# A change to a kernel

A Trainium2 kernel in raw Bass. Each change is traced through the code before it is run; then its result is given, and at the end why.

## The inputs

From the reference program:

~~~python
kernel_name = 'mk_flamingo_gated_d1_seqx_r4_ea1c3d'
~~~

The reference program's inputs, by name, type and shape:

~~~text
x: float32 [8, 256, 512]
ctx_2048: float32 [8, 256, 512]
g_xattn: float32 [1]
g_ffn: float32 [1]
L0_ffn_w1: float32 [2048, 512]
L0_ffn_b1: float32 [2048]
L0_ffn_w2: float32 [512, 2048]
L0_ffn_b2: float32 [512]
~~~

## The kernel

This version passes the check below. Parts that the changes do not touch are left out, as marked.

~~~python
from contextlib import ExitStack
import concourse.bass as bass
from concourse import mybir
F32 = mybir.dt.float32
BF16 = mybir.dt.bfloat16
F16 = mybir.dt.float16
ACT = mybir.ActivationFunctionType
ALU = mybir.AluOpType
AX = mybir.AxisListType
P = 128
B, S, D = 8, 256, 512
H, HD = 16, 32
INNER = 2048
NT = S // P
NC = D // P
NI = INNER // P
NN = INNER // 512
PAIRS = H // 2
GROUPS = H // 4
# ... lines 20 to 26 stand in the diff
BIAS = 9
CREDIT = 1
EPS_LN = 1e-5
EPS_RMS = 1e-6
EPS_Q = 1e-5
QMAX = 127.0
ROUND16 = 1536.0
class Batch:
    def __init__(self, n, half, parity):
        self.n, self.half, self.par = n, half, parity
def hold(eng, passed, sem, value):
    eng.wait_ge(sem, value)
    if not isinstance(value, int):
        eng.sem_inc(passed, 1)
class Chain:
    def __init__(self, eng, passed, sem):
        self.passed = passed
        self.eng, self.sem, self.base, self.count = eng, sem, 0, 0
# ... lines 45 to 50 left out
    def hold(self):
        hold(self.eng, self.passed, self.sem, self.base + self.count)
    def link(self, ins):
        self.mark(ins)
        self.hold()
def pipeline(eng, step, chain=None):
    step(Batch(0, 0, 0), attn=True, ffn=False, prep=True)
    rounds = (B - 2) // 2
    before = chain.count if chain else 0
    with eng.Fori(0, rounds) as i:
        if chain:
            chain.base, chain.count = chain.per_round * i + before, 0
        step(Batch(2 * i + 1, i, 1), attn=True, ffn=True, prep=True)
        step(Batch(2 * i + 2, i + 1, 0), attn=True, ffn=True, prep=True)
# ... lines 65 to 68 left out
    step(Batch(B - 1, (B - 1) // 2, 1), attn=True, ffn=True, prep=False)
    step(Batch(B, B // 2, 0), attn=False, ffn=True, prep=False)
def build(nc, x, ctxT, ctx, g_xattn, g_ffn, w1T, b1, w2T, b2, out):
    with ExitStack() as stack:
        def sb(name, shape, dt=F32):
            return stack.enter_context(nc.sbuf_tensor(name, shape, dt))
        def sem(name):
            return stack.enter_context(nc.semaphore(name))
# ... lines 77 to 79 left out
        ones_f = sb("ones_f", [P, P])
# ... lines 81 to 90 left out
        w2_sign = sb("w2_sign", [P, NI, D], F16)
        mag_part = sb("mag_part", [P, 2, 4])
        mag = sb("mag", [P, 2])
# ... lines 94 to 99 left out
        k_stack = [sb(f"k_stack{i}", [P, H, S], F16) for i in range(2)]
        q_stack = [sb(f"q_stack{i}", [P, H, S], F16) for i in range(2)]
# ... lines 102 to 112 left out
        kh = sb("kh", [P, NC, S], F16)
        kl = sb("kl", [P, NC, S], F16)
        qh = sb("qh", [P, NC, S], F16)
        ql = sb("ql", [P, NC, S], F16)
# ... lines 117 to 150 left out
        hT = [sb(f"hT{t}", [P, NI, P], F16) for t in range(NT)]
        y_out = [sb(f"y_out{t}", [P, D]) for t in range(NT)]
        ps_s = [stack.enter_context(nc.psum_tensor(f"ps_s{i}", [P, 2, 512], F32)) for i in range(2)]
        ps_q = [stack.enter_context(nc.psum_tensor(f"ps_q{i}", [P, 2, S], F32)) for i in range(2)]
        ps_f = [stack.enter_context(nc.psum_tensor(f"ps_f{i}", [P, 512], F32)) for i in range(2)]
        maxT_ps = ps_s[1][0:2 * H, 0, CAUSAL:512].bitcast(F16)
        mag_ps = ps_f[0][:, 0:2]
# ... lines 158 to 168 left out
        mag_added = sem("mag_added")
        mag_spread = sem("mag_spread")
        b1_split = sem("b1_split")
        b1_placed = sem("b1_placed")
        scales_made = sem("scales_made")
        b2_done = sem("b2_done")
        x_loaded = [sem(f"x_loaded{i}") for i in range(2)]
# ... lines 176 to 183 stand in the diff
        rstd_ready = sem("rstd_ready")
        xn_ready = sem("xn_ready")
        q_turned = sem("q_turned")
        qh_ready = sem("qh_ready")
        ql_ready = sem("ql_ready")
        k_amax_ready = sem("k_amax_ready")
        k_top_ready = sem("k_top_ready")
        k_scale_ready = sem("k_scale_ready")
        kh_ready = sem("kh_ready")
        kl_ready = sem("kl_ready")
        scores_ready = sem("scores_ready")
        scores_used = sem("scores_used")
# ... lines 196 to 198 left out
        shifted_ready = sem("shifted_ready")
# ... lines 200 to 202 left out
        oT_ready = sem("oT_ready")
# ... lines 204 to 223 left out
        y_done = sem("y_done")
        passed = {e: sem(f"passed_{e}") for e in ("sp", "pool", "dve")}
        dve_order = sem("dve_order")
        pool_order = sem("pool_order")
        block = stack.enter_context(nc.Block())
# ... lines 229 to 231 left out
        out_d = out.rearrange("b (t p) d -> b t p d", p=P)
# ... lines 233 to 235 left out
        def _(sp):
            def load(b):
                n, half, par = b.n, b.half, b.par
                if not isinstance(n, int) or n >= 2:
                    hold(sp, passed['sp'], mid_ready, GROUPS * (n - 1))
                sp.dma_start(x_in[par][:], x_d[n]).then_inc(x_loaded[par], 16)
                if not isinstance(n, int) or n >= 1:
                    hold(sp, passed['sp'], kl_ready, n)
                sp.dma_start(kT[:], kT_d[n]).then_inc(k_loaded, 16)
# ... lines 245 to 271 stand in the diff
            sp.dma_start(b1_rest[:], b1.to_broadcast((BIAS, INNER))).then_inc(small_loaded, 16)
            sp.dma_start(b2_row[:], b2.to_broadcast((P, D))).then_inc(small_loaded, 16)
# ... lines 274 to 281 stand in the diff
                sp.dma_start(b1_parts[rows], b1_part[part - 1][rows]).then_inc(b1_placed, 16)
            def load_weights(pieces):
                for piece in pieces:
                    if piece >= 2:
                        hold(sp, passed['sp'], w_signed, piece - 1)
                        hold(sp, passed['sp'], w_summed, piece - 1)
# ... lines 288 to 290 left out
                        dst = dst.rearrange("p (i n) -> p i n", i=4)
                    sp.dma_start(dst, src).then_inc(w_loaded[piece % 2], 16)
            def step(b, attn, ffn, prep):
                nxt = Batch(b.n + 1, b.half + b.par, 1 - b.par)
                if prep:
                    load(nxt)
# ... lines 297 to 310 stand in the diff
        @block.gpsimd
        def _(pool):
            order = Chain(pool, passed['pool'], pool_order)
            order.link(pool.memset(minus_half[:], -0.5))
            for m in (ident_f, ident_b, ident_h):
                order.link(pool.memset(m[:], 0.0))
# ... lines 317 to 321 left out
            order.link(pool.memset(q_stack[1][0:2 * H], 0.0))
            for first in (0, H):
                order.link(pool.affine_select(
                    out=q_stack[1][0:2 * H], in_=q_stack[1][0:2 * H], pattern=[[-1, H], [0, S]],
                    compare_op=ALU.not_equal, fill=1.0, base=-first, channel_multiplier=1))
            pool.sem_inc(pick_made, 1)
            order.link(pool.memset(minus_one[:], -1.0))
            pool.memset(ones_f[:], 1.0).then_inc(consts_made, 1)
            pool.memset(v_aug[:], 1.0).then_inc(consts_made, 1)
            order.link(pool.memset(minus_half[:], -0.5))
            def copy_v(b):
                hold(pool, passed['pool'], v_loaded, 16 * (b.n + 1))
                if isinstance(b.n, int) and b.n == 0:
                    pool.wait_ge(consts_made, 6)
                    hold(pool, passed['pool'], tanh_done, 1)
                else:
                    hold(pool, passed['pool'], pv_ready, PAIRS * b.n)
                pool.tensor_scalar(v_aug[:, :, :, 0:HD], v_in[:], tanhs[:, 0:1], 0.0,
                                   ALU.mult, ALU.add).then_inc(v_ready, 1)
            def norm1(n):
                hold(pool, passed['pool'], stats_q, n + 1)
                pool.tensor_tensor(rstd_q[:], var_q[:], minus_half[:], ALU.pow).then_inc(rstd_ready, 1)
            def reduce_k(n):
                hold(pool, passed['pool'], k_amax_ready, n + 1)
                pool.partition_all_reduce(k_top[:], k_amax[:], P,
                                          bass.bass_isa.ReduceOp.max).then_inc(k_top_ready, 1)
# ... lines 348 to 354 stand in the diff
            norm1(0)
            k_high(Batch(0, 0, 0))
            def rms_h(f, t):
                at = slice(t, t + 1)
                hold(pool, passed['pool'], ssq_done, NT * f + t + 1)
                order.link(pool.tensor_scalar(w_h[:, at], ssq[:, at], 1.0, INNER * EPS_RMS,
                                              ALU.mult, ALU.add))
                order.link(pool.tensor_tensor(gain_h[:, at], w_h[:, at], minus_half[:, 0:1], ALU.pow))
                hold(pool, passed['pool'], amax_h_ready, NT * f + t + 1)
# ... lines 364 to 372 left out
            def scale_y(n):
                hold(pool, passed['pool'], stats_y, n + 1)
                pool.tensor_tensor(gain_y[:], w_y[:], minus_half[:], ALU.pow).then_inc(gain_y_ready, 1)
                hold(pool, passed['pool'], lim_y_ready, n + 1)
                if isinstance(n, int) and n == 0:
# ... lines 378 to 388 left out
            def add_b2(f, par):
                if isinstance(f, int) and f == 0:
                    pool.wait_ge(b2_done, 1)
                hold(pool, passed['pool'], y_int_ready, NT * (f + 1))
                pool.tensor_tensor(x_mid[par][:], x_mid[par][:],
                                   b2_gated[:, None, :].to_broadcast((P, NT, D)),
                                   ALU.add).then_inc(mid_gated, 1)
            def step(b, attn, ffn, prep):
                n, f = b.n, b.n - 1
                nxt = Batch(n + 1, b.half + b.par, 1 - b.par)
                def mask_probs(p):
                    hold(pool, passed['pool'], exp_done, PAIRS * n + p + 1)
                    for j in range(2):
                        diag = pT[p % 4][:, j, :].rearrange("p (s q) -> p s q", q=P)[:, 0::2, :]
                        last = pool.affine_select(out=diag, in_=diag, pattern=[[0, 2], [1, P]],
                                                  compare_op=ALU.is_ge, fill=0.0, base=0,
                                                  channel_multiplier=-1)
                    last.then_inc(probs_ready, 1)
                def add_residual(g):
                    hold(pool, passed['pool'], att_ready, GROUPS * n + g + 1)
                    if g == 0:
                        hold(pool, passed['pool'], x_loaded[b.par], 16 * (b.half + 1))
                    cols = slice(g * P, (g + 1) * P)
                    pool.tensor_tensor(x_mid[b.par][:, :, cols], x_in[b.par][:, :, cols],
                                       att[:, :, cols], ALU.add).then_inc(mid_ready, 1)
                def round_tile(t):
                    rms_h(f, t)
# ... lines 416 to 435 stand in the diff
                    mask_probs(7)
                    add_residual(2)
                    add_residual(3)
                    scale_y(n)
            order.per_round = 2 * POOL_LINKS
            pipeline(pool, step, order)
        @block.scalar
        def _(act):
            act.wait_ge(small_loaded, 64)
            act.activation(tanhs[:], gates[:], ACT.Tanh).then_inc(tanh_done, 1)
            def q_high(b):
# ... lines 447 to 453 stand in the diff
            q_high(Batch(0, 0, 0))
            def step(b, attn, ffn, prep):
                n, f = b.n, b.n - 1
                def sign(piece):
                    act.wait_ge(w_loaded[piece % 2], 16 * (piece // 2 + 1))
                    dst = w1_sign[:, piece, :] if piece < 4 else \
                        w2_sign[:, 4 * (piece - 4):4 * (piece - 3), :].rearrange("p i n -> p (i n)")
                    act.activation(dst, h[piece % 2][:], ACT.Sign).then_inc(w_signed, 1)
                def turn_y(t):
                    act.wait_ge(y_turned, NT * f + t + 1)
                    act.activation(yT[:, :, t, :], ps_f[t][:, 0:256].bitcast(F16)
                                   .rearrange("p (c q) -> p c q", q=P), ACT.Copy,
                                   bias=-ROUND16).then_inc(yT_ready, 1)
# ... lines 467 to 475 left out
                def exp(p):
                    act.wait_ge(shifted_ready, PAIRS * n + p + 1)
                    if p >= 4:
                        act.wait_ge(pv_ready, PAIRS * n + p - 3)
                    elif not (isinstance(n, int) and n == 0):
                        act.wait_ge(pv_ready, PAIRS * (n - 1) + p + 5)
                    act.activation(pT[p % 4][:], ps_s[0][:, :, 0:CAUSAL], ACT.Exp,
                                   scale=exp_scale[b.par][:]).then_inc(exp_done, 1)
                def keep_oT(p):
                    act.wait_ge(pv_ready, PAIRS * n + p + 1)
                    if p >= 4:
                        act.wait_ge(o_ready, GROUPS * n + (p - 4) // 2 + 1)
                    elif not (isinstance(n, int) and n == 0):
                        act.wait_ge(o_ready, GROUPS * (n - 1) + p // 2 + 3)
                    act.activation(oT[p % 4][:], ps_q[p % 2][:, 0, :], ACT.Copy).then_inc(oT_ready, 1)
                def turn_h(t, half):
                    act.wait_ge(h_turned, 2 * (NT * f + t) + half + 1)
# ... lines 493 to 520 stand in the diff
                    for k in range(5, 8):
# ... lines 522 to 541 stand in the diff
                            sign(piece)
                else:
# ... lines 544 to 557 stand in the diff
                        for t in range(NT):
# ... lines 559 to 571 stand in the diff
                for j in range(2):
                    s, q, k = ps_s[1][:, j, :], q_stack[b.par][rows, 2 * p + j], \
                        k_stack[b.par][rows, 2 * p + j]
                    pe.matmul(s[:, 0:P], q[:, 0:P], k[:, 0:P], start=True, stop=False,
                              skip_group_check=True)
                    pe.matmul(s[:, P:CAUSAL], q[:, P:S], k[:, 0:S], start=False, stop=False,
# ... lines 578 to 581 left out
                last.then_inc(scores_ready, 1)
            def turn_max(b):
                pe.wait_ge(max_split, b.n + 1)
                for t in range(NT):
                    last = pe.transpose(maxT_ps[:, t * P:(t + 1) * P], max_hl[:, t, :], ident_h[:])
                last.then_inc(max_turned, 1)
            def shifted(b, p):
# ... lines 589 to 593 left out
                if p or not (isinstance(n, int) and n == 0):
                    pe.wait_ge(exp_done, PAIRS * n + p)
                for j in range(2):
                    s, q, k = ps_s[0][:, j, :], q_stack[b.par][:, 2 * p + j], \
                        k_stack[b.par][:, 2 * p + j]
                    pe.matmul(s[:, 0:S], k[:, 0:P], q[:, 0:S], start=True, stop=True)
                    last = pe.matmul(s[:, S:CAUSAL], k[:, P:S], q[:, P:S], start=True, stop=True)
                last.then_inc(shifted_ready, 1)
            def times_v(b, p, prep):
                n = b.n
# ... lines 604 to 617 stand in the diff
                                         v_aug[:, k, 2 * p + j, :], pT[p % 4][:, j, keys],
                                         start=k == 0, stop=k == 1)
                last.then_inc(pv_ready, 1)
            def turn_back(b, p):
                n, g = b.n, p // 2
                pe.wait_ge(oT_ready, PAIRS * n + p + 1)
                if p % 2 == 0:
                    if g:
                        pe.wait_ge(att_ready, GROUPS * n + g)
                    elif not (isinstance(n, int) and n == 0):
# ... lines 628 to 633 left out
            def turn_y(f, t):
                pe.wait_ge(y_int_ready, NT * f + t + 1)
                if t == 0:
                    pe.wait_ge(y_done, NT * f + CREDIT)
# ... lines 638 to 647 left out
            def up(f, k):
# ... lines 649 to 663 left out
            def turn_h(f, t, half):
                if half:
                    pe.wait_ge(hT_ready, 2 * (NT * f + t) + 1)
                else:
# ... lines 668 to 670 left out
                    else:
                        pe.wait_ge(y_done, NT * f + 1 + CREDIT)
# ... lines 673 to 677 left out
            def down(f, t, chunks=range(NI)):
                if chunks[0] == 0:
                    pe.wait_ge(hT_ready, 2 * (NT * f + t) + 2)
                for i in chunks:
                    last = pe.matmul(ps_f[0][:, :], hT[t][:, i, :], w2_sign[:, i, :],
                                     start=i == 0, stop=i == NI - 1)
                if chunks[-1] == NI - 1:
                    last.then_inc(down_ready, 1)
            def step(b, attn, ffn, prep):
# ... lines 687 to 766 stand in the diff
                            turn_h(f, t, half)
                        down(f, t)
                if not ffn:
                    pe.wait_ge(mag_added, 1)
                    pe.matmul(mag_ps, ones_f[:], mag[:], start=True,
                              stop=True).then_inc(mag_spread, 1)
                    pe.wait_ge(scales_made, 1)
# ... lines 774 to 782 stand in the diff
            order = Chain(dve, passed['dve'], dve_order)
            order.per_round = 2 * DVE_LINKS
            def stats1(n, half, par):
                dve.wait_ge(x_loaded[par], 16 * (half + 1))
                if not (isinstance(n, int) and n == 0):
# ... lines 788 to 790 left out
            def stats1_sum(n):
                order.hold()
# ... lines 793 to 796 left out
            def norm1(n, par):
                dve.wait_ge(rstd_ready, n + 1)
                if not (isinstance(n, int) and n == 0):
                    dve.wait_ge(q_turned, 2 * n)
                for t in range(NT):
                    last = dve.tensor_scalar(xn[:, t, :], x_in[par][:, t, :], mv_q[:, t, 0:1],
                                             rstd_q[:, t:t + 1], ALU.subtract, ALU.mult)
                last.then_inc(xn_ready, 1)
            def q_low(b):
# ... lines 806 to 812 stand in the diff
            def k_largest(n):
                dve.wait_ge(k_loaded, 16 * (n + 1))
                if not (isinstance(n, int) and n == 0):
                    dve.wait_ge(k_top_ready, n)
                dve.tensor_reduce(k_amax[:], kT[:], AX.XY, ALU.max,
                                  apply_absolute_value=True).then_inc(k_amax_ready, 1)
            def k_exponent(n):
                dve.wait_ge(k_top_ready, n + 1)
                if not (isinstance(n, int) and n == 0):
                    dve.wait_ge(kh_ready, n)
# ... lines 823 to 828 left out
                order.mark(dve.reciprocal(k_scale[:], k_pow2[:]))
                order.mark(dve.tensor_scalar(exp_scale[par][:], k_pow2[:], SCALE / K_TOP, None, ALU.mult))
                order.wait()
                dve.tensor_scalar(k_scale[:], k_scale[:], K_TOP, None,
                                  ALU.mult).then_inc(k_scale_ready, 1)
# ... lines 834 to 845 stand in the diff
                    last = dve.tensor_reduce(neg_max[:, t, 2 * p:2 * p + 2], s[:, :, cols], AX.X,
                                             ALU.max, negate=True)
                last.then_inc(scores_used, 1)
            def split_max(n):
                dve.wait_ge(scores_used, PAIRS * (n + 1))
                if not (isinstance(n, int) and n == 0):
                    dve.wait_ge(max_turned, n)
                order.mark(dve.tensor_copy(max_hl[:, :, 0:H], neg_max[:]))
                order.wait()
                dve.tensor_tensor(max_hl[:, :, H:2 * H], neg_max[:], max_hl[:, :, 0:H],
                                  ALU.subtract).then_inc(max_split, 1)
            def spread_max(n, par):
                dve.wait_ge(max_turned, n + 1)
                order.mark(dve.tensor_copy(maxT[PARTS * HD:P, :], maxT_ps))
                order.wait()
                for heads in (slice(0, 4), slice(4, H)):
                    dve.tensor_copy(q_stack[par][PARTS * HD:P, heads, :],
                                    maxT[PARTS * HD:P, None, :].to_broadcast((
                                        2 * H, heads.stop - heads.start, S))).then_inc(max_ready, 1)
            def scale_att(n, g):
                dve.wait_ge(o_ready, GROUPS * n + g + 1)
                order.mark(dve.reciprocal(inv_sum[:], o_group[:, :, :, HD]))
                order.wait()
                if not (isinstance(n, int) and n == 0):
                    dve.wait_ge(mid_ready, GROUPS * (n - 1) + g + 1)
                dve.tensor_tensor(
                    att[:, :, g * P:(g + 1) * P].rearrange("p t (h e) -> p t h e", e=HD),
                    o_group[:, :, :, 0:HD], inv_sum[:, :, :, None].to_broadcast((P, NT, 4, HD)),
                    ALU.mult).then_inc(att_ready, 1)
            def y_sums(n, par):
                dve.wait_ge(mid_ready, GROUPS * (n + 1))
                for t in range(NT):
                    order.mark(dve.bn_stats(bn_y[:, t, :], x_mid[par][:, t, :]))
            def y_stats():
                order.hold()
                for t in range(NT):
                    order.mark(dve.bn_aggr(mv_y[:, t, :], bn_y[:, t, :]))
            def y_centre(par):
                order.wait()
                dve.tensor_scalar(w_y[:], mv_y[:, :, 1], D * (1 + EPS_RMS), D * EPS_RMS * EPS_LN,
                                  ALU.mult, ALU.add).then_inc(stats_y, 1)
                for t in range(NT):
                    order.mark(dve.tensor_scalar(xc[:, t, :], x_mid[par][:, t, :], mv_y[:, t, 0:1],
                                                 None, ALU.subtract))
                order.wait()
                order.mark(dve.tensor_reduce(amax_y[:], xc[:], AX.X, ALU.max,
                                             apply_absolute_value=True))
            def y_limit(n):
                dve.wait_ge(gain_y_ready, n + 1)
                order.wait()
                order.mark(dve.tensor_tensor(lim_y[:], amax_y[:], gain_y[:], ALU.mult))
                order.wait()
                order.mark(dve.tensor_scalar(lim_y[:], lim_y[:], EPS_Q, None, ALU.max))
                order.wait()
                order.mark(dve.reciprocal(inv_y[:], lim_y[:]))
                order.hold()
                dve.sem_inc(lim_y_ready, 1)
            def y_round(n):
# ... lines 904 to 908 left out
                if not (isinstance(n, int) and n == 0):
# ... lines 910 to 913 left out
            def largest_h(f, t):
                dve.wait_ge(gelu_done, NN * (NT * f + t + 1))
                dve.tensor_reduce(amax_h[:, t:t + 1], h[t][:], AX.X, ALU.max,
                                  apply_absolute_value=True).then_inc(amax_h_ready, 1)
            def finish(f, par, t):
                dve.wait_ge(down_ready, NT * f + t + 1)
                dve.wait_ge(mid_gated, f + 1)
                dve.wait_ge(out_stored[t], 16 * (f + CREDIT))
                dve.scalar_tensor_tensor(out=y_out[t][:], in0=ps_f[0][:, :], scalar=dq_h[:, t:t + 1],
                                         in1=x_mid[par][:, t, :], op0=ALU.mult,
                                         op1=ALU.add).then_inc(y_done, 1)
# ... lines 925 to 930 left out
            def add_weights():
                dve.wait_ge(w_summed, 8)
                dve.tensor_reduce(mag[:], mag_part[:], AX.X, ALU.add).then_inc(mag_added, 1)
                dve.tensor_scalar(b2_gated[:], b2_row[:], tanhs[:, 1:2], None,
                                  ALU.mult).then_inc(b2_done, 1)
            def weight_scales():
                dve.wait_ge(mag_spread, 1)
                order.mark(dve.tensor_scalar(w_scale[:], mag_ps, 1.0 / (INNER * D), 1.0 / QMAX,
# ... lines 939 to 953 left out
            dve.sem_inc(y_done, CREDIT)
            k_largest(0)
            stats1(0, 0, 0)
            stats1_sum(0)
            norm1(0, 0)
            k_exponent(0)
            k_scales(0)
            q_low(Batch(0, 0, 0))
# ... lines 962 to 971 stand in the diff
                nxt = Batch(n + 1, b.half + b.par, other)
# ... lines 973 to 1029 stand in the diff
def kernel(x, ctx_2048, g_xattn, g_ffn, L0_ffn_w1, L0_ffn_b1, L0_ffn_w2, L0_ffn_b2):
    import numpy as np
    import concourse.bacc as bacc
    from concourse.bass_utils import run_bass_kernel_spmd
    arrays = {
        "x": x,
# ... lines 1036 to 1052 left out
~~~

## The check

Each version is built for the chip and then run in the instruction-level simulator with its race detector on. The run must end, and the outputs must be finite and agree with the reference within bounds. A version can fail by a data race, a semaphore race, a deadlock, NaN or inf, wrong values, a read of memory that it has not written, or a refusal by the build. The simulator fills memory that was never written with NaN and refuses most reads of bytes that still belong to an earlier tile.

## Change 1, to the kernel above

~~~diff
--- before.py
+++ after.py
@@ -20,7 +20,9 @@
 CAUSAL = P + S
 SCALE = float(HD) ** -0.5
 PARTS = 3
-STACKED = 16 * 4 * PARTS
+STACKED = 16 * 2 * PARTS
+ORDER = (0, 2, 4, 6, 1, 3, 5, 7)
+EARLY = 4
 K_TOP = 16.0
 TINY = 1e-30
 MASKED = -1.0e30
@@ -176,8 +178,8 @@
         k_loaded = sem("k_loaded")
         v_loaded = sem("v_loaded")
         pick_placed = sem("pick_placed")
-        k_stacked = [sem(f"k_stacked{i}") for i in range(2)]
-        q_stacked = [sem(f"q_stacked{i}") for i in range(2)]
+        k_stacked = [[sem(f"k_stacked{i}{j}") for j in range(2)] for i in range(2)]
+        q_stacked = [[sem(f"q_stacked{i}{j}") for j in range(2)] for i in range(2)]
         out_stored = [sem(f"out_stored{t}") for t in range(NT)]
         v_ready = sem("v_ready")
         stats_q = sem("stats_q")
@@ -245,27 +247,30 @@
                 if not isinstance(n, int) or n >= 1:
                     hold(sp, passed['sp'], v_ready, n)
                 sp.dma_start(v_in[:], v_d[n]).then_inc(v_loaded, 16)
-            def stack_parts(parts, stacked, done):
+            def stack_half(parts, stacked, half, done):
                 for group, part in enumerate(parts):
-                    for j in range(4):
+                    for j in (2 * half, 2 * half + 1):
                         sp.dma_start(stacked[HD * group:HD * group + HD, j::4, :],
                                      part[HD * j:HD * j + HD, :, :]).then_inc(done, 16)
-            def stack_q(b):
-                hold(sp, passed['sp'], qh_ready, 2 * (b.n + 1))
-                hold(sp, passed['sp'], ql_ready, 2 * (b.n + 1))
-                if not isinstance(b.n, int) or b.n >= 2:
-                    hold(sp, passed['sp'], shifted_ready, PAIRS * (b.n - 1))
-                if isinstance(b.n, int) and b.n == 1:
-                    sp.wait_ge(pick_placed, 32)
-                stack_parts((qh, qh, ql), q_stack[b.par], q_stacked[b.par])
-            def stack_k(b):
-                hold(sp, passed['sp'], kh_ready, b.n + 1)
-                hold(sp, passed['sp'], kl_ready, b.n + 1)
-                if not isinstance(b.n, int) or b.n >= 2:
-                    hold(sp, passed['sp'], shifted_ready, PAIRS * (b.n - 1))
-                stack_parts((kh, kl, kh), k_stack[b.par], k_stacked[b.par])
-            for t in range(NT):
-                sp.sem_inc(out_stored[t], 16 * CREDIT)
+            def stack_q(b, half):
+                if half == 0:
+                    hold(sp, passed['sp'], ql_ready, 2 * (b.n + 1))
+                    hold(sp, passed['sp'], qh_ready, 2 * (b.n + 1))
+                    if isinstance(b.n, int) and b.n == 1:
+                        sp.wait_ge(pick_placed, 32)
+                stack_half((qh, qh, ql), q_stack[b.par], half, q_stacked[b.par][half])
+            def stack_k(b, half):
+                if half == 0:
+                    hold(sp, passed['sp'], kh_ready, b.n + 1)
+                    hold(sp, passed['sp'], kl_ready, b.n + 1)
+                    if not isinstance(b.n, int) or b.n >= 2:
+                        hold(sp, passed['sp'], shifted_ready, PAIRS * (b.n - 1))
+                stack_half((kh, kl, kh), k_stack[b.par], half, k_stacked[b.par][half])
+            def stack(b):
+                stack_k(b, 0)
+                stack_q(b, 0)
+                stack_k(b, 1)
+                stack_q(b, 1)
             load(Batch(0, 0, 0))
             sp.dma_start(gates[:, 0:1], g_xattn.to_broadcast((P, 1))).then_inc(small_loaded, 16)
             sp.dma_start(gates[:, 1:2], g_ffn.to_broadcast((P, 1))).then_inc(small_loaded, 16)
@@ -274,8 +279,7 @@
             sp.wait_ge(pick_made, 1)
             for i in range(2):
                 sp.dma_start(k_stack[i][PARTS * HD:P], q_stack[1][0:2 * H]).then_inc(pick_placed, 16)
-            stack_k(Batch(0, 0, 0))
-            stack_q(Batch(0, 0, 0))
+            stack(Batch(0, 0, 0))
             sp.wait_ge(b1_split, 1)
             for part in range(1, 3):
                 rows = slice(3 * part, 3 * part + 3)
@@ -297,14 +301,9 @@
                 if not ffn:
                     load_weights(range(4))
                 if prep:
-                    stack_k(nxt)
-                    stack_q(nxt)
+                    stack(nxt)
                 if not ffn:
                     load_weights(range(4, 8))
-                if ffn:
-                    for t in range(NT):
-                        hold(sp, passed['sp'], y_done, NT * (b.n - 1) + t + 1 + CREDIT)
-                        sp.dma_start(out_d[b.n - 1, t], y_out[t][:]).then_inc(out_stored[t], 16)
             pipeline(sp, step)
             for t in range(NT):
                 sp.wait_ge(out_stored[t], 16 * (B + CREDIT))
@@ -348,7 +347,8 @@
             def k_high(b):
                 hold(pool, passed['pool'], k_scale_ready, b.n + 1)
                 if not (isinstance(b.n, int) and b.n == 0):
-                    hold(pool, passed['pool'], k_stacked[1 - b.par], STACKED * (b.half + b.par))
+                    for stacked in k_stacked[1 - b.par]:
+                        hold(pool, passed['pool'], stacked, STACKED * (b.half + b.par))
                 pool.tensor_scalar(kh[:], kT[:], k_scale[:], 0.0, ALU.mult,
                                    ALU.add).then_inc(kh_ready, 1)
             reduce_k(0)
@@ -416,20 +416,25 @@
                     round_h(f, t)
                 if attn:
                     copy_v(b)
-                    for p in range(4):
-                        mask_probs(p)
-                if ffn:
-                    add_b2(f, 1 - b.par)
                 if prep:
                     reduce_k(n + 1)
                     norm1(n + 1)
+                if ffn:
+                    add_b2(f, 1 - b.par)
+                if prep:
                     k_high(nxt)
                 if ffn:
                     round_tile(0)
+                if attn:
+                    mask_probs(0)
+                    mask_probs(1)
+                if ffn:
                     round_tile(1)
                 if attn:
+                    mask_probs(2)
+                    mask_probs(3)
+                    add_residual(0)
                     mask_probs(4)
-                    add_residual(0)
                     mask_probs(5)
                     add_residual(1)
                     mask_probs(6)
@@ -447,7 +452,8 @@
                 for half in range(2):
                     act.wait_ge(q_turned, 2 * b.n + half + 1)
                     if half == 0 and not (isinstance(b.n, int) and b.n == 0):
-                        act.wait_ge(q_stacked[1 - b.par], STACKED * (b.half + b.par))
+                        for stacked in q_stacked[1 - b.par]:
+                            act.wait_ge(stacked, STACKED * (b.half + b.par))
                     act.activation(qh[:, 2 * half:2 * half + 2, :],
                                    ps_q[half][:],
                                    ACT.Copy).then_inc(qh_ready, 1)
@@ -493,28 +499,21 @@
                     act.activation(hT[t][:, 8 * half:8 * half + 8, :],
                                    ps_f[0][:, :].bitcast(F16).rearrange("p (i q) -> p i q", q=P),
                                    ACT.Copy, bias=-ROUND16).then_inc(hT_ready, 1)
-                if attn:
-                    exp(0)
-                    exp(1)
-                    keep_oT(0)
-                    exp(2)
-                    keep_oT(1)
-                    exp(3)
-                    keep_oT(2)
+                def store():
+                    for t in range(NT):
+                        act.wait_ge(y_done, NT * f + t + 1 + CREDIT)
+                        act.dma_start(out_d[f, t], y_out[t][:]).then_inc(out_stored[t], 16)
                 if ffn:
                     for t in range(NT):
                         turn_y(t)
                     act.activation(dq_partsT[:], dq_ps, ACT.Copy).then_inc(bias_ready, 1)
-                if not ffn:
-                    sign(0)
-                    sign(1)
-                if attn:
-                    keep_oT(3)
-                if ffn:
                     for k in range(4):
                         gelu(k)
                     square(0)
                     gelu(4)
+                else:
+                    sign(0)
+                    sign(1)
                 if prep:
                     q_high(Batch(n + 1, b.half + b.par, 1 - b.par))
                 if ffn:
@@ -522,20 +521,28 @@
                         gelu(k)
                     square(1)
                 if attn:
-                    exp(4)
+                    exp(0)
+                    exp(1)
                     if ffn:
                         turn_h(0, 0)
                         turn_h(0, 1)
-                    exp(5)
-                    keep_oT(4)
-                    exp(6)
-                    keep_oT(5)
+                    exp(2)
+                    keep_oT(0)
+                    exp(3)
+                    keep_oT(1)
+                    exp(4)
+                    keep_oT(2)
                     if ffn:
                         turn_h(1, 0)
-                    exp(7)
-                    keep_oT(6)
+                    exp(5)
+                    keep_oT(3)
                     if ffn:
                         turn_h(1, 1)
+                    exp(6)
+                    keep_oT(4)
+                    exp(7)
+                    keep_oT(5)
+                    keep_oT(6)
                     keep_oT(7)
                     if not ffn:
                         for piece in range(2, 8):
@@ -544,14 +551,16 @@
                     for t in range(NT):
                         for half in range(2):
                             turn_h(t, half)
+                if ffn:
+                    store()
             pipeline(act, step)
         @block.tensor
         def _(pe):
             pe.wait_ge(consts_made, 6)
             def turn_q(b):
                 pe.wait_ge(xn_ready, b.n + 1)
-                if not (isinstance(b.n, int) and b.n == 0):
-                    pe.wait_ge(oT_ready, PAIRS * (b.n - 1) + 4)
+                if not (isinstance(b.n, int) and b.n <= 1):
+                    pe.wait_ge(oT_ready, PAIRS * (b.n - 1))
                 for half in range(2):
                     for k in range(2):
                         c = 2 * half + k
@@ -559,13 +568,13 @@
                             last = pe.transpose(ps_q[half][:, k, t * P:(t + 1) * P],
                                                 xn[:, t, c * P:(c + 1) * P], ident_f[:])
                     last.then_inc(q_turned, 1)
-            def scores(b, p):
-                n = b.n
-                if p == 0:
-                    pe.wait_ge(k_stacked[b.par], STACKED * (b.half + 1))
-                    pe.wait_ge(q_stacked[b.par], STACKED * (b.half + 1))
-                if p:
-                    pe.wait_ge(scores_used, PAIRS * n + p)
+            def scores(b, i):
+                n, p = b.n, ORDER[i]
+                if i in (0, PAIRS // 2):
+                    pe.wait_ge(k_stacked[b.par][p % 2], STACKED * (b.half + 1))
+                    pe.wait_ge(q_stacked[b.par][p % 2], STACKED * (b.half + 1))
+                if i:
+                    pe.wait_ge(scores_used, PAIRS * n + i)
                 elif not (isinstance(n, int) and n == 0):
                     pe.wait_ge(max_ready, 2 * n - 1)
                 rows = slice(0, PARTS * HD)
@@ -604,14 +613,12 @@
                 pe.wait_ge(probs_ready, PAIRS * n + p + 1)
                 if p == 0:
                     pe.wait_ge(v_ready, n + 1)
-                if p in (4, 5) and prep:
-                    pe.wait_ge(ql_ready, 2 * (n + 1) + p - 3)
-                    pe.wait_ge(qh_ready, 2 * (n + 1) + p - 3)
+                if p < 2 and (prep or (isinstance(n, int) and n == 0)):
+                    m = n + 1 if prep else n
+                    pe.wait_ge(ql_ready, 2 * m + p + 1)
+                    pe.wait_ge(qh_ready, 2 * m + p + 1)
                 elif p >= 2 or not (isinstance(n, int) and n == 0):
                     pe.wait_ge(oT_ready, PAIRS * n + p - 1)
-                else:
-                    pe.wait_ge(ql_ready, p + 1)
-                    pe.wait_ge(qh_ready, p + 1)
                 for k, keys, queries in ((0, slice(0, S), slice(0, S)), (1, slice(S, CAUSAL), slice(P, S))):
                     for j in range(2):
                         last = pe.matmul(ps_q[p % 2][2 * HD * j:2 * HD * (j + 1), 0, queries],
@@ -687,80 +694,83 @@
                 n, f = b.n, b.n - 1
                 nxt = Batch(n + 1, b.half + b.par, 1 - b.par)
                 if attn:
+                    scores(b, 4)
+                if ffn:
+                    for t in range(NT):
+                        turn_y(f, t)
+                if attn:
+                    scores(b, 5)
+                if ffn:
+                    up(f, 0)
+                if attn:
+                    scores(b, 6)
+                if ffn:
+                    up(f, 1)
+                    up(f, 2)
+                if attn:
+                    scores(b, 7)
+                if ffn:
+                    up(f, 3)
+                if prep:
+                    turn_q(nxt)
+                if ffn:
+                    up(f, 4)
+                    up(f, 5)
+                if attn:
+                    turn_max(b)
+                if ffn:
+                    up(f, 6)
+                if attn:
                     shifted(b, 0)
+                if ffn:
+                    up(f, 7)
+                if attn:
                     shifted(b, 1)
+                    if ffn:
+                        turn_h(f, 0, 0)
                     times_v(b, 0, prep)
+                    if ffn:
+                        turn_h(f, 0, 1)
                     shifted(b, 2)
                     times_v(b, 1, prep)
+                    turn_back(b, 0)
                     shifted(b, 3)
+                    if ffn:
+                        down(f, 0, range(8))
                     times_v(b, 2, prep)
+                    turn_back(b, 1)
                     shifted(b, 4)
-                if ffn:
-                    for t in range(NT):
-                        turn_y(f, t)
-                    up(f, 0)
-                if attn:
+                    if ffn:
+                        down(f, 0, range(8, NI))
                     times_v(b, 3, prep)
-                if ffn:
-                    for k in range(1, 5):
-                        up(f, k)
-                if prep:
-                    turn_q(nxt)
-                if ffn:
-                    for k in range(5, 8):
-                        up(f, k)
-                if attn:
-                    turn_back(b, 0)
-                    turn_back(b, 1)
+                    turn_back(b, 2)
+                    shifted(b, 5)
                     if ffn:
-                        turn_h(f, 0, 0)
+                        turn_h(f, 1, 0)
                     times_v(b, 4, prep)
+                    turn_back(b, 3)
+                    shifted(b, 6)
                     if ffn:
-                        turn_h(f, 0, 1)
-                    shifted(b, 5)
+                        turn_h(f, 1, 1)
+                    times_v(b, 5, prep)
+                    turn_back(b, 4)
+                    shifted(b, 7)
                     if prep:
                         scores(nxt, 0)
-                    turn_back(b, 2)
-                    turn_back(b, 3)
+                    times_v(b, 6, prep)
+                    turn_back(b, 5)
                     if prep:
                         scores(nxt, 1)
-                    times_v(b, 5, prep)
-                    shifted(b, 6)
+                    times_v(b, 7, prep)
+                    turn_back(b, 6)
                     if ffn:
-                        down(f, 0, range(8))
+                        down(f, 1, range(3))
+                    turn_back(b, 7)
+                    if ffn:
+                        down(f, 1, range(3, NI))
                     if prep:
                         scores(nxt, 2)
-                    if ffn:
-                        down(f, 0, range(8, NI))
-                    turn_back(b, 4)
-                    times_v(b, 6, prep)
-                    shifted(b, 7)
-                    if prep:
                         scores(nxt, 3)
-                    turn_back(b, 5)
-                    if ffn:
-                        turn_h(f, 1, 0)
-                    times_v(b, 7, prep)
-                    if ffn:
-                        turn_h(f, 1, 1)
-                    turn_back(b, 6)
-                    if prep:
-                        scores(nxt, 4)
-                    turn_back(b, 7)
-                    if prep:
-                        scores(nxt, 5)
-                    if ffn:
-                        down(f, 1, range(5))
-                    if prep:
-                        scores(nxt, 6)
-                    if ffn:
-                        down(f, 1, range(5, 10))
-                    if prep:
-                        scores(nxt, 7)
-                    if ffn:
-                        down(f, 1, range(10, NI))
-                    if prep:
-                        turn_max(nxt)
                 else:
                     for t in range(NT):
                         for half in range(2):
@@ -774,9 +784,8 @@
                     pe.wait_ge(w_signed, 8)
                     pe.wait_ge(b1_placed, 32)
             turn_q(Batch(0, 0, 0))
-            for p in range(PAIRS):
-                scores(Batch(0, 0, 0), p)
-            turn_max(Batch(0, 0, 0))
+            for i in range(EARLY):
+                scores(Batch(0, 0, 0), i)
             pipeline(pe, step)
         @block.vector
         def _(dve):
@@ -806,7 +815,8 @@
                 for half in range(2):
                     dve.wait_ge(qh_ready, 2 * b.n + half + 1)
                     if half == 0 and not (isinstance(b.n, int) and b.n == 0):
-                        dve.wait_ge(q_stacked[1 - b.par], STACKED * (b.half + b.par))
+                        for stacked in q_stacked[1 - b.par]:
+                            dve.wait_ge(stacked, STACKED * (b.half + b.par))
                     two = slice(2 * half, 2 * half + 2)
                     dve.tensor_tensor(ql[:, two, :], ps_q[half][:],
                                       qh[:, two, :], ALU.subtract).then_inc(ql_ready, 1)
@@ -834,12 +844,14 @@
             def k_low(b):
                 dve.wait_ge(kh_ready, b.n + 1)
                 if not (isinstance(b.n, int) and b.n == 0):
-                    dve.wait_ge(k_stacked[1 - b.par], STACKED * (b.half + b.par))
+                    for stacked in k_stacked[1 - b.par]:
+                        dve.wait_ge(stacked, STACKED * (b.half + b.par))
                 dve.scalar_tensor_tensor(out=kl[:], in0=kT[:], scalar=k_scale[:], in1=kh[:],
                                          op0=ALU.mult, op1=ALU.subtract).then_inc(kl_ready, 1)
-            def row_max(n, p):
-                dve.wait_ge(scores_ready, PAIRS * n + p + 1)
-                if p == 0 and not (isinstance(n, int) and n == 0):
+            def row_max(n, i):
+                p = ORDER[i]
+                dve.wait_ge(scores_ready, PAIRS * n + i + 1)
+                if i == 0 and not (isinstance(n, int) and n == 0):
                     dve.wait_ge(max_split, n)
                 s = ps_s[1]
                 for t, cols in ((0, slice(0, P)), (1, slice(P, CAUSAL))):
@@ -962,10 +974,8 @@
             k_low(Batch(0, 0, 0))
             dve.wait_ge(tanh_done, 1)
             split_b1()
-            for p in range(PAIRS):
-                row_max(0, p)
-            split_max(0)
-            spread_max(0, 0)
+            for i in range(EARLY):
+                row_max(0, i)
             def step(b, attn, ffn, prep):
                 n, f = b.n, b.n - 1
                 other = 1 - b.par
@@ -973,57 +983,58 @@
                 if prep:
                     k_largest(n + 1)
                     stats1(n + 1, nxt.half, other)
+                if attn:
+                    row_max(n, 4)
+                if prep:
                     stats1_sum(n + 1)
                     k_exponent(n + 1)
+                if attn:
+                    row_max(n, 5)
+                if prep:
                     norm1(n + 1, other)
                     k_scales(other)
-                if not ffn:
+                if attn:
+                    row_max(n, 6)
+                    row_max(n, 7)
+                    split_max(n)
+                if prep:
+                    k_low(nxt)
+                if ffn:
+                    largest_h(f, 0)
+                if prep:
+                    q_low(nxt)
+                if attn:
+                    spread_max(n, b.par)
+                if ffn:
+                    largest_h(f, 1)
+                else:
                     weights((0, 1))
-                if ffn:
-                    largest_h(f, 0)
-                if prep:
-                    k_low(nxt)
-                    q_low(nxt)
-                if ffn:
-                    largest_h(f, 1)
                 if attn:
                     scale_att(n, 0)
+                if ffn:
+                    finish(f, other, 0)
+                if attn:
+                    scale_att(n, 1)
+                    scale_att(n, 2)
                     if prep:
                         row_max(n + 1, 0)
-                    scale_att(n, 1)
+                    scale_att(n, 3)
                     if prep:
                         row_max(n + 1, 1)
-                        row_max(n + 1, 2)
-                if ffn:
-                    finish(f, other, 0)
-                if attn:
-                    if prep:
-                        row_max(n + 1, 3)
-                    scale_att(n, 2)
-                    if prep:
-                        row_max(n + 1, 4)
-                    scale_att(n, 3)
-                    if prep:
-                        row_max(n + 1, 5)
-                    y_sums(n, b.par)
-                    if prep:
-                        row_max(n + 1, 6)
-                    y_stats()
-                    y_centre(b.par)
-                    if prep:
-                        row_max(n + 1, 7)
-                        split_max(n + 1)
-                    y_limit(n)
                     if not ffn:
-                        spread_max(n + 1, other)
                         weights(range(2, 8))
                         add_weights()
                         weight_scales()
+                    y_sums(n, b.par)
+                    y_stats()
+                    y_centre(b.par)
+                    y_limit(n)
                     y_round(n)
                 if ffn:
                     finish(f, other, 1)
-                if prep and ffn:
-                    spread_max(n + 1, other)
+                if prep:
+                    row_max(n + 1, 2)
+                    row_max(n + 1, 3)
             pipeline(dve, step, order)
 DVE_LINKS = 25
 POOL_LINKS = 18
~~~

### Trace

1. The hunks, in order.
 - Constants: `STACKED` goes from 16·4·3 = 192 to 16·2·3 = 96; `ORDER` and `EARLY = 4` are new.
 - `k_stacked` and `q_stacked` become semaphores per parity and half.
 - SP: `stack_parts` becomes `stack_half`. The `shifted_ready` hold leaves `stack_q`, and the loop `sp.sem_inc(out_stored[t], 16 * CREDIT)` is gone.
 - SP prologue calls `stack`; the output stores leave SP's step.
 - Pool: `k_high` waits on both halves, and the step is reordered (`mask_probs`, `reduce_k`, `norm1`, `add_b2`).
 - ACT: `q_high` waits on both halves, `store()` is new, and exp/keep_oT/turn_h are reordered.
 - PE: the oT wait of `turn_q`, `scores` by index `i`, the waits of `times_v` for p < 2, the whole step order, and four early scores in the prologue.
 - DVE: `q_low` and `k_low` waits, `row_max` by index, four early row maxima, and a reordered step.

2. Do the halves match `ORDER`? `j in (2 * half, 2 * half + 1)` with `j::4` gives half 0 heads 0,1,4,5,8,9,12,13, which are pairs 0,2,4,6. Half 1 gives pairs 1,3,5,7. `scores` waits on index `p % 2` at i = 0 and i = 4, just where `ORDER` changes half. Each half issues 3·2 DMAs of 16, which is 96 = `STACKED`. The wait is for the whole total of the DMAs sharing the semaphore. This closes.

3. Is `q_stack[b.par]` overwritten too early without its `shifted_ready` hold? `stack` calls `stack_k(b, 0)` first, and that holds `shifted_ready, PAIRS * (b.n - 1)` on the same SP stream. SP issues the q DMAs only after passing it. For n = 2 the value is 8, so all of batch 0's shifted scores are done. That hold covers both tensors.

4. Does `turn_q` overwrite `ps_q` while it is in use? For n = 1 no oT wait remains. Its earlier use is q of batch 0, read by `q_high` and `q_low`. PE has already passed `q_stacked[0][0] >= 96` in `scores`, and SP issued those DMAs after `ql_ready >= 2` and `qh_ready >= 2`. For n = 2 the wait is `oT_ready >= 8`, covering all of batch 0, and PE has issued no `times_v` of batch 1 by then. At n = 7, p = 0, the `elif` wait is 8·7−1 = 55, which is `keep_oT(6)` of batch 6, the last user of `ps_q[0]`. For n = 0, p = 0, m = 1 gives 3, the first half of q of batch 1. All ordered.

5. `maxT_ps` lies in bank 0 of `ps_s[1]`, which `scores` also writes. `turn_max(b)` follows `max_split`, which follows eight `scores_used`. `scores(nxt, 0)` waits `max_ready >= 2n+1`, after the copy out of `maxT_ps`. No overlap is visible.

6. The first step (n = 0, `ffn=False`, `prep=True`) by hand on SP. `load_weights(range(4))` blocks at piece 3 on `w_signed >= 2` and `w_summed >= 2`. ACT signs pieces 0 and 1 before `q_high`. DVE runs `weights((0, 1))` after `spread_max(0)`, whose turn comes from PE's `turn_max(0)`. None of that needs `stack` of batch 1, so SP goes on to stack batch 1.

7. PE at the end of that step, with `ffn` false:
 - `scores(nxt, 0)` waits `max_ready >= 1`, met by `spread_max(0)`.
 - `scores(nxt, 1)` waits `scores_used >= 9`.
 - `scores(nxt, 2)` waits `scores_used >= 10`.
 - `scores(nxt, 3)` waits `PAIRS * n + i` = 8+3 = 11.
 - Only then comes `if not ffn:` with `pe.wait_ge(mag_added, 1)` and the matmul that does `.then_inc(mag_spread, 1)`.

8. DVE in the same step: `scale_att(0, 2)`, `row_max(1, 0)` (count 9), `scale_att(0, 3)`, `row_max(1, 1)` (count 10). Next come `weights(range(2, 8))`, `add_weights()` and `weight_scales()`. The last begins with `dve.wait_ge(mag_spread, 1)`. `row_max(1, 2)`, which would make the count 11, stands at the very end of the step, after `y_round(n)`.

9. Does something else supply either value? `scores_used` rises once per `row_max`: eight for batch 0 (four in the prologue, four in step 0) plus two make 10. `mag_spread` has the one printed producer, that PE matmul. So PE sits at `scores(1, 3)` waiting for 11, DVE sits in `weight_scales` waiting for `mag_spread`, and each needs the other to pass. Before the change, all eight `row_max(n + 1, ...)` and `split_max(n + 1)` stood before `weight_scales()`, so PE reached the `mag` matmul. This is a cycle on every schedule.

10. The removed credit loop. `finish` still waits `out_stored[t] >= 16 * (f + CREDIT)`: 16 at f = 0. The remaining increment is `store()`, which waits for `y_done` of `NT * f + t + 1 + CREDIT` = 2 at t = 0, while DVE's own credit gives only 1. That needs `finish(0, ..., 0)` first. No added line gives the initial 16, and SP's last wait is still `16 * (B + CREDIT)` = 144 against 8·16 = 128 from stores. An unprinted second credit would have made the earlier store-reuse wait one batch too lax, so none is to be supposed. This is a second block, met in step 1, behind the first.

11. Remaining places. `finish` writes `y_out[t]`, and `store` reads it after `y_done`; the ACT-issued DMA from SBUF to DRAM is legal. `k_high`, `k_low`, `q_high` and `q_low` wait on both halves of the other parity: nxt = 1 waits 96 on parity 0, nxt = 2 waits 96 on parity 1, both matching what was issued. On Pool, `norm1(1)` comes before `k_high`, and DVE produces `k_amax` and `stats_q` for it before `row_max(0, 6)`, so the front of the step moves. `mask_probs` follows the same order as `exp` on ACT. No race in step 0 was found before the stop.

12. Weighing. Two faults, both certain hangs. The first met is the PE–DVE cycle in step 0: `scores(nxt, 3)` against `weight_scales`. Behind it stands the missing `out_stored` credit, which would stop `finish(0)` in the next step. The accesses looked at in steps 2 to 5 are ordered by the waits quoted there. The forecast is a deadlock.

Verdict before the run: it deadlocks (chance of passing: 2 in 100).

### Result

The version deadlocked.

~~~text
DeadlockException: Deadlock detected!
simulate(): machine quiescent with 39 timeline(s) still parked — deadlock:
  core 0 I-1038: parked on SemWait { wait: SyncWait { sync_type: semaphore, id: 161, ant_name: Some("y_turned"), wait_mode: sem_ge_reg, wait_value: None, wait_reg: Some("Activation_tmp_1035") }, receive_overhead_ns: 8 }
  core 0 I-171: parked on SemWait { wait: SyncWait { sync_type: semaphore, id: 129, ant_name: Some("v_ready"), wait_mode: sem_ge_reg, wait_value: None, wait_reg: Some("SP_tmp_160") }, receive_overhead_ns: 0 }
  core 0 I-1753: parked on SemWait { wait: SyncWait { sync_type: semaphore, id: 142, ant_name: Some("scores_used"), wait_mode: sem_ge_imm, wait_value: Some(11), wait_reg: None }, receive_overhead_ns: 29 }
[cut]
~~~

## Trying a fix

Steps 7 to 9 already found this: `scores_used` with 11 is PE in `scores(nxt, 3)`, while DVE needs `mag_spread` before `row_max(1, 2)`; DVE's row is in the cut part. `y_turned` and `v_ready` wait behind it. Step 10's missing `out_stored` credit also needs mending.

~~~diff
--- before.py
+++ after.py
@@ -447,4 +447,6 @@
         @block.scalar
         def _(act):
+            for t in range(NT):
+                act.sem_inc(out_stored[t], 16 * CREDIT)
             act.wait_ge(small_loaded, 64)
             act.activation(tanhs[:], gates[:], ACT.Tanh).then_inc(tanh_done, 1)
@@ -1023,4 +1025,6 @@
                         row_max(n + 1, 1)
                     if not ffn:
+                        row_max(n + 1, 2)
+                        row_max(n + 1, 3)
                         weights(range(2, 8))
                         add_weights()
@@ -1033,5 +1037,5 @@
                 if ffn:
                     finish(f, other, 1)
-                if prep:
+                if prep and ffn:
                     row_max(n + 1, 2)
                     row_max(n + 1, 3)
~~~

In step 0 both late row maxima now precede `weight_scales`, so `scores_used` reaches 11 and PE reaches the `mag` matmul. The credit gives `finish(0)` its 16 and SP's last wait its 144; each store still follows `y_done`. No chain link is added. The reordered later steps never ran, so a race or block resting on left-out PSUM views or waits may still show. A pass is likely. Chance of passing: 82 in 100.

The patched version passed the check.

The patched version passed, so both blocks are gone in the simulator; it was not run on a chip. The patch cures the fault. Moving `row_max(n + 1, 2)` alone would break the cycle; `row_max(n + 1, 3)` need not move for that. PE's `mag` matmul could instead go ahead of `scores(nxt, 3)`. No run tested the `out_stored` hunk alone.

## Why change 1 failed

The rule comes from the code: a wait stands in its engine's program order, so an increment placed behind it comes only after it is met. Two engines that each stand at a wait whose only missing increment lies behind the other's wait never go on. In the earlier kernel all eight `row_max` stood before `weight_scales()`, which let PE through, and SP gave the store credit before its first load. A chip would hang too, since the waits cannot be met in any timing (not run).

The trace in hindsight. The forecast of a deadlock was right. Steps 7 to 9 decided it.

Step 10's missing `out_stored` credit follows from the printed lines: `finish` at f = 0 needs 16, and `store()` needs `y_done` 2 before giving any. The failing run stopped without showing that second block. The patched version adds the credit on ACT and passes, so it lacks this fault, though no run left the credit out with the cycle cured. Step 10's "none is to be supposed" rested on unprinted lines; the pass with one added credit agrees with it. Step 6 relied on the left-out source of `w_summed`.

To carry over. When work for the next batch is moved across a one-time exchange between two engines, write out both engines' order for that special first step and check that no two waits each have the increment they need behind the other. When a block of waits and stores moves to another engine, check that some engine still gives any initial credit its waits count on.
